# A change to a kernel

A Trainium2 kernel in raw Bass. Each change is traced through the code before it is run; then its result is given, and at the end why.

## The inputs

From the reference program:

~~~python
kernel_name = 'mk_early_fusion_embed_d1_tok_img768_r4_a48635'
~~~

The reference program's inputs, by name, type and shape:

~~~text
x: float32 [64, 3, 64, 64]
x_txt: int32 [64, 32]
fside_BS_position: float32 [64, 32]
fside_BS_age: float32 [64, 32]
itok_BS_0_3: int32 [64, 32]
L0_tok_gamma: float32 [768]
L0_tok_beta: float32 [768]
L0_tok_W_proj: float32 [192, 768]
L0_tok_b_proj: float32 [192]
L0_txt_token_emb: float32 [8000, 192]
L0_txt_seg_emb: float32 [4, 192]
L0_txt_w_age: float32 [1, 191]
L0_txt_b_age: float32 [1, 191]
L0_txt_w0_age: float32 [1, 1]
L0_txt_b0_age: float32 [1, 1]
L0_txt_w_abs: float32 [1, 191]
L0_txt_b_abs: float32 [1, 191]
L0_txt_w0_abs: float32 [1, 1]
L0_txt_b0_abs: float32 [1, 1]
L0_txt_alpha_age: float32 []
L0_txt_alpha_abs: float32 []
L0_txt_alpha_seg: float32 []
L0_attn_bm_in_w: float32 [384, 192]
L0_attn_bm_in_b: float32 [384]
L0_attn_bm_out_w: float32 [192, 192]
L0_attn_bm_out_b: float32 [192]
L0_attn_m_in_w: float32 [768, 192]
L0_attn_m_conv_w: float32 [384, 4]
L0_attn_m_conv_b: float32 [384]
L0_attn_m_xproj_w: float32 [44, 384]
L0_attn_m_dt_w: float32 [384, 12]
L0_attn_m_dt_b: float32 [384]
L0_attn_m_A_log: float32 [384, 16]
L0_attn_m_D: float32 [384]
L0_attn_m_out_w: float32 [192, 384]
L0_attn_ln_g: float32 [192]
L0_attn_ln_b: float32 [192]
L0_ffn_router_w: float32 [8, 192]
L0_ffn_Wg: float32 [8, 768, 192]
L0_ffn_Wu: float32 [8, 768, 192]
L0_ffn_Wd: float32 [8, 192, 768]
~~~

## The kernel

This version passes the check below. Parts that the changes do not touch are left out, as marked.

~~~python
from contextlib import ExitStack
import math
import concourse.bass as bass
from concourse import mybir
F32 = mybir.dt.float32
BF16 = mybir.dt.bfloat16
I32 = mybir.dt.int32
F16 = mybir.dt.float16
ALU = mybir.AluOpType
ACT = mybir.ActivationFunctionType
AX = mybir.AxisListType
B, L, LI, LT = 64, 48, 16, 32
D, DI, NS, R = 192, 384, 16, 12
KH = D // 2
PD = 768
CB = 8
NCH = B // CB
T = CB * L
NT = T // 128
NC = DI // 128
NG = 4
GN = NS // NG
UD = NG * NC
U2 = 2 * UD
NRING = 4
HALF = GN // 2
AHEAD = 2
KC = 3
EPS = 1e-5
E, HF = 8, 768
NTOK = B * L
NTT = NTOK // 128
NJ = 2 * NTT + E - 1
# ... lines 34 to 41 left out
class Steps:
    def __init__(self, sem, names):
        self.sem, self.names = sem, names.split()
    def after(self, name, turn):
        return len(self.names) * turn + self.names.index(name) + 1
def wait(eng, sem, value):
    if isinstance(value, int) and value <= 0:
        return
    eng.wait_ge(sem, value)
def build_mamba(nc, a, dram, ident, logits, sem):
    with ExitStack() as ctx:
        def sb(name, shape, dt=F32):
            return ctx.enter_context(nc.sbuf_tensor(name, shape, dt))
# ... lines 55 to 61 left out
        w2t = sb("w2t", [128, NC, D])
# ... lines 63 to 94 left out
        pneg = sb("pneg", [128, 1])
        prs = sb("prs", [128, 2])
        hst = sb("hst", [128, NT, 6])
        hmv = sb("hmv", [128, NT, 2])
        hrs = sb("hrs", [128, 2, NT])
        h_new = sb("h_new", [128, NT, D])
        x1_new = sb("x1_new", [128, NT, D])
        xT = sb("xT", [KH + 1, 2, CB, L])
# ... lines 103 to 113 left out
        yg = sb("yg", [128, 2, NC, T])
        hb = sb("hb", [128, NT, D])
        hb_next = sb("hb_next", [128, NT, D])
        x1 = sb("x1", [128, NT, D])
# ... lines 118 to 123 left out
        spare = yg[:].rearrange("p d o t -> p (d o t)")[:, 0:XW]
# ... lines 125 to 133 left out
        py = pb("py", [128, 512])
# ... lines 135 to 152 left out
        dtu_ok = sem("step_times_input")
        dbu_ok = sem("dbu_ready")
        scan_ok = sem("scan_done")
        hc_ok = sem("hc_ready")
# ... lines 157 to 162 stand in the diff
        x1_ok = sem("x1_kept")
        full = [sem(f"front{i}_filled") for i in range(2)]
        free = [sem(f"front{i}_freed") for i in range(2)]
        qfull = sem("back_filled")
        qfree = sem("back_freed")
        img_ps = sem("image_projected")
        img_sb = sem("image_evacuated")
        passes = {e: sem(f"passes_{e}") for e in ("SP", "Pool", "DVE")}
# ... lines 171 to 178 stand in the diff
        dv = Steps(sem("dir_dve"), "m r dt")
        ds = Steps(sem("dir_act"), "silu x exp ln w")
        qv = Steps(sem("back_dve"), "stat aggr stat3 aggr3")
        qp = Steps(sem("back_pool"), "norm gain h2 x3")
        qa = Steps(sem("back_act"), "ln rs ln3 rs3")
        FJOBS = [("xT0", 1), ("xT1", 1)]
# ... lines 185 to 189 left out
        JOB = {}
        nfull, nfree = [0, 0], [0, 0]
        for i, (name, readers) in enumerate(FJOBS):
            b = i % 2
            JOB[name] = (b, nfull[b], nfree[b])
            nfull[b] += 1
            nfree[b] += readers
        def job_start(pe, name, c):
            b, _, fr = JOB[name]
            wait(pe, free[b], nfree[b] * c + fr)
            return pf[b]
        def job_wait(eng, name, c):
            b, fu, _ = JOB[name]
            eng.wait_ge(full[b], nfull[b] * c + fu + 1)
            return pf[b]
        def job_read(eng, name, c):
            b, _, fr = JOB[name]
            eng.wait_ge(free[b], nfree[b] * c + fr + dict(FJOBS)[name])
        def jsem(name, which):
            return (full if which == "full" else free)[JOB[name][0]]
        QJ = 5
        def alone(eng):
            eng.sem_inc(passes[eng.engine.name], 1)
        def sp_load(sp, c):
            if not isinstance(c, int) or c > 0:
                wait(sp, fp.sem, fp.after("theta", c - 1))
                alone(sp)
                wait(sp, fv.sem, fv.after("pstat", c - 1))
                alone(sp)
                wait(sp, img_ps, c)
                alone(sp)
                wait(sp, rows_in, 64 * c)
                alone(sp)
# ... lines 223 to 226 left out
        def pool_rows(gp, c):
            gp.wait_ge(ids_in, 32 * c + 32)
            wait(gp, fv.sem, fv.after("txt1", c - 1))
            alone(gp)
# ... lines 231 to 233 left out
        def pool_segments(gp, c):
            gp.wait_ge(rows_in, 64 * c + 64)
            alone(gp)
            gp.tensor_scalar(fl3(seg_rows), fl3(seg_rows), alpha[:, 2:3], None, ALU.mult).then_inc(seg_ok, 1)
            gp.wait_ge(seg_ok, 2 * c + 1)
            gp.tensor_tensor(fl3(tok_rows), fl3(tok_rows), fl3(seg_rows), ALU.add).then_inc(seg_ok, 1)
# ... lines 240 to 246 stand in the diff
            gp.wait_ge(hb_next_ok, c + 1)
            wait(gp, qp.sem, qp.after("h2", c - 1))
# ... lines 249 to 255 stand in the diff
            pe.wait_ge(patch_in, 32 * c + 32)
            wait(pe, qfree, QJ * (c - 2) + 2)
            for k in range(PD // 128):
                mm = pe.matmul(pq[:, 0:D], pT[:, k, :], gw[:, k, :], start=(k == 0), stop=(k == PD // 128 - 1))
            mm.then_inc(img_ps, 1)
        def dve_patch_stats(v, c):
            v.wait_ge(patch_in, 32 * c + 32)
            wait(v, fv.sem, fv.after("paggr", c - 1))
            for i in range(2):
                o = v.bn_stats(pst[:, i, :], ptok[:, 384 * i:384 * i + 384])
            o.then_inc(fv.sem, 1)
            v.wait_ge(fv.sem, fv.after("pstat", c))
            wait(v, fa.sem, fa.after("lnp", c - 1))
            alone(v)
            v.bn_aggr(pmv[:], pst[:].rearrange("p a k -> p (a k)")).then_inc(fv.sem, 1)
            v.wait_ge(fv.sem, fv.after("paggr", c))
            v.tensor_scalar(pneg[:], pmv[:, 0:1], -1.0, None, ALU.mult).then_inc(fv.sem, 1)
        def pool_phase(gp, c):
            gp.wait_ge(ids_in, 32 * c + 32)
            wait(gp, fa.sem, fa.after("lin", c - 1))
            alone(gp)
            wait(gp, fv.sem, fv.after("res3", c - 1))
            alone(gp)
# ... lines 279 to 283 left out
            for s in range(2):
                o = gp.tensor_tensor(theta[:, s], theta[:, s], b_tau[:, s, :].unsqueeze(1).to_broadcast([128, 2, D]), ALU.add)
            o.then_inc(fp.sem, 1)
        def whole_turns(eng, c):
            eng.wait_ge(fp.sem, fp.after("theta", c))
            wait(eng, qfull, QJ * (c - 2))
            alone(eng)
# ... lines 291 to 293 left out
            eng.wait_ge(fp.sem, fp.after("turn", c))
            alone(eng)
            eng.tensor_scalar(turns[:], turns[:], MAGIC, -MAGIC, ALU.add, ALU.add).then_inc(fp.sem, 1)
        def dve_reduce(v, c):
            v.wait_ge(fp.sem, fp.after("round", c))
            wait(v, fv.sem, fv.after("txt2", c - 1))
            v.scalar_tensor_tensor(fl(resid), fl(turns), -C1, fl(theta), ALU.mult, ALU.add).then_inc(fv.sem, 1)
            v.wait_ge(fv.sem, fv.after("res1", c))
            v.scalar_tensor_tensor(fl(resid), fl(turns), -C2, fl(resid), ALU.mult, ALU.add).then_inc(fv.sem, 1)
            v.wait_ge(fv.sem, fv.after("res2", c))
            v.scalar_tensor_tensor(fl(resid), fl(turns), -C3, fl(resid), ALU.mult, ALU.add).then_inc(fv.sem, 1)
            v.wait_ge(fv.sem, fv.after("res3", c))
# ... lines 306 to 308 left out
            o.then_inc(fv.sem, 1)
        def fl(t):
            return t[:].rearrange("p a b c -> p (a b c)")
        def act_sin(act, c):
            act.wait_ge(fv.sem, fv.after("paggr", c))
            wait(act, fv.sem, fv.after("img", c - 1))
            act.activation(prs[:, 0:1], pmv[:, 1:2], ACT.Ln, bias=eps[:]).then_inc(fa.sem, 1)
            act.wait_ge(fa.sem, fa.after("lnp", c))
            act.activation(prs[:, 1:2], prs[:, 0:1], ACT.Exp, scale=-0.5).then_inc(fa.sem, 1)
            act.preload_act_table_set("silu_and_others")
            act.wait_ge(fv.sem, fv.after("clamp", c))
            for s in range(2):
                o = act.activation(resid[:, s, :, 0:D - 1], resid[:, s, :, 0:D - 1], ACT.Sin, bias=halfpi[:] if s == 0 else 0.0)
            o.then_inc(fa.sem, 1)
            act.preload_act_table_set("natural_log_exp_and_others")
            act.activation(resid[:, :, :, D - 1:D], theta[:, :, :, D - 1:D], ACT.Copy).then_inc(fa.sem, 1)
        def dve_embed(v, c):
            v.wait_ge(img_ps, c + 1)
            wait(v, fv.sem, fv.after("img", c - 1))
            v.wait_ge(fv.sem, fv.after("pneg", c))
# ... lines 329 to 335 stand in the diff
            v.wait_ge(seg_ok, 2 * c + 2)
            for t in range(2):
                o = v.scalar_tensor_tensor(h_new[:, 1 + t, :], resid[:, 0, t, :], am[:, 0:1], tok_rows[:, t, :], ALU.mult, ALU.add)
            o.then_inc(fv.sem, 1)
            v.wait_ge(fv.sem, fv.after("txt1", c))
            for t in range(2):
                o = v.scalar_tensor_tensor(h_new[:, 1 + t, :], resid[:, 1, t, :], am[:, 1:2], h_new[:, 1 + t, :], ALU.mult, ALU.add)
            o.then_inc(fv.sem, 1)
            v.wait_ge(fv.sem, fv.after("txt2", c))
            for t in range(NT):
                o = v.bn_stats(hst[:, t, :], h_new[:, t, :])
# ... lines 347 to 353 stand in the diff
            o.then_inc(fv.sem, 1)
        def act_embed_rs(act, c):
            act.wait_ge(fv.sem, fv.after("haggr", c))
# ... lines 357 to 374 stand in the diff
                    mm = pe.transpose(p[0:KH, 128 * t:128 * t + 128], x1_new[:, t, k * KH:(k + 1) * KH], ident[:])
                mm.then_inc(jsem(f"xT{k}", "full"), 1)
        def act_xT(act, c):
            if not isinstance(c, int) or c > 0:
                wait(act, full[JOB[f"xz1_{2 * NC - 1}"][0]], nfull[JOB[f"xz1_{2 * NC - 1}"][0]] * (c - 1) + JOB[f"xz1_{2 * NC - 1}"][1] + 1)
                wait(act, full[JOB[f"xz1_{2 * NC - 2}"][0]], nfull[JOB[f"xz1_{2 * NC - 2}"][0]] * (c - 1) + JOB[f"xz1_{2 * NC - 2}"][1] + 1)
            for k in range(2):
                p = job_wait(act, f"xT{k}", c)
                act.activation(xT[0:KH, k, :, 0:LI], p[0:KH, 0:128].rearrange("p (b l) -> p b l", b=CB), ACT.Copy)
                o = act.activation(xT[0:KH, k, :, LI:L], p[0:KH, 128:T].rearrange("p (b l) -> p b l", b=CB), ACT.Copy)
                o.then_inc(jsem(f"xT{k}", "free"), 1)
        def pe_xz(pe, c, d, tiles):
            if tiles[0] == 0:
                job_read(pe, "xT1", c)
                if at_start(c) and d == 1:
                    pe.wait_ge(set_act, len(GROUPS) + 3)
            for o in tiles:
                p = job_start(pe, f"xz{d}_{o}", c)
                for k in range(2):
                    rows = KH + k
                    mm = pe.matmul(p[:, 0:T], wxz[0:rows, d, k, 128 * o:128 * o + 128], xT[0:rows, k].rearrange("p b l -> p (b l)"), start=(k == 0), stop=(k == 1))
                mm.then_inc(jsem(f"xz{d}_{o}", "full"), 1)
        def act_xz(act, c, d, tiles):
            e = 2 * c + d
            if tiles[0] >= NC:
                wait(act, gated, NC * (e - 2) + tiles[-1] - NC + 1)
            else:
                wait(act, dv.sem, dv.after("r", e - 1))
            for o in tiles:
                p = job_wait(act, f"xz{d}_{o}", c)
                if o < NC:
                    out = xc[:, o, :, KC:KC + L]
                    op = act.activation(out, p[:, 0:T].rearrange("p (b l) -> p b l", b=CB), ACT.Copy)
                else:
                    op = act.activation(zs[:, d, o - NC, :], p[:, 0:T], ACT.Copy)
                op.then_inc(jsem(f"xz{d}_{o}", "free"), 1)
        def pe_conv(pe, c, d, tiles):
            for o in tiles:
                job_read(pe, f"xz{d}_{o}", c)
                p = job_start(pe, f"cv{d}_{o}", c)
                for k in range(KC + 1):
                    at = k if d == 0 else 2 * KC - k
                    mm = pe.matmul(p[:, 0:T], tap_diag[:, o, k, :], xc[:, o, :, at:at + L], start=(k == 0), stop=(k == KC))
                mm.then_inc(jsem(f"cv{d}_{o}", "full"), 1)
# ... lines 419 to 439 left out
        def pe_bc(pe, c, d):
# ... lines 441 to 445 left out
            for i in range(NC):
                mm = pe.matmul(p[0:2 * NS + R, 0:T], xpw[:, i, :], u[:, d, i, :], start=(i == 0), stop=(i == NC - 1))
            mm.then_inc(jsem(f"bc{d}", "full"), 1)
        def act_bc(act, c, d):
# ... lines 450 to 452 left out
            act.activation(proj[:], p[0:2 * NS + R, 0:T], ACT.Copy).then_inc(jsem(f"bc{d}", "free"), 1)
# ... lines 454 to 463 left out
        def pe_dt(pe, c, d, tiles):
            job_read(pe, f"bc{d}", c)
            for o in tiles:
                p = job_start(pe, f"dt{d}_{o}", c)
                pe.matmul(p[:, 0:T], dtw[2 * NS:2 * NS + R, 128 * o:128 * o + 128], proj[2 * NS:2 * NS + R, :], start=True, stop=True).then_inc(jsem(f"dt{d}_{o}", "full"), 1)
# ... lines 469 to 494 left out
        def dve_steps(v, c, d):
# ... lines 496 to 500 left out
            v.scalar_tensor_tensor(err, one_plus, -1.0, err, ALU.add, ALU.subtract).then_inc(dv.sem, 1)
            v.wait_ge(dv.sem, dv.after("r", e))
            v.tensor_tensor(dt_[:, d], dt_[:, d], ea[:], ALU.subtract).then_inc(dv.sem, 1)
# ... lines 504 to 537 left out
        def pool_input(gp, c, w):
# ... lines 539 to 549 left out
            gp.tensor_tensor(ring[:, w % NRING], dtu[:, d, o, :].unsqueeze(1).to_broadcast([128, GN, T]), brep[:, ng], ALU.mult).then_inc(dbu_ok, 1)
        def dve_input(v):
# ... lines 552 to 556 left out
            v.tensor_tensor(ring[:, 0], dtu[:, 0, 0, :].unsqueeze(1).to_broadcast([128, GN, T]), brep[:, 0], ALU.mult).then_inc(dbu_ok, 1)
        def dve_scan(v, c, w):
            d, o, ng = unit(w)
            e, U = 2 * c + d, U2 * c + w
# ... lines 561 to 570 left out
        def pe_sum(pe, c, w):
            d, o, ng = unit(w)
            e, U = 2 * c + d, U2 * c + w
            if ng == 0:
                wait(pe, y_sb, NC * e + o)
            for i in range(GN):
                if i % HALF == 0:
                    pe.wait_ge(hc_ok, 2 * U + i // HALF + 1)
                mm = pe.matmul(py[:, 0:T], ident[:], ring[:, w % NRING, i, :], start=(ng == 0 and i == 0), stop=False)
            if ng == NG - 1:
                mm = pe.matmul(py[:, 0:T], skip_diag[:, o, :], u[:, d, o, :], start=False, stop=True)
            mm.then_inc(y_ok, 1)
        def act_y(act, c, d, o):
            wait(act, qfull, QJ * (c - 1) + 2)
            act.wait_ge(filled, 32)
            act.wait_ge(y_ok, U2 * c + UD * d + NG * (o + 1))
            for lo, hi in ((0, LI), (LI, L)):
                yv = py[:, 0:T].rearrange("p (b l) -> p b l", b=CB)[:, :, lo:hi]
                op = act.activation(yg[:, d, o, CB * lo:CB * hi].rearrange("p (b l) -> p b l", b=CB), yv, ACT.Copy)
            op.then_inc(y_sb, 1)
        def pool_gate(gp, c, d, o):
# ... lines 592 to 594 left out
            for lo, hi in ((0, LI), (LI, L)):
                zv = zs[:, d, o, :].rearrange("p (b l) -> p b l", b=CB)[:, :, lo:hi]
                yv = yg[:, d, o, CB * lo:CB * hi].rearrange("p (b l) -> p b l", b=CB)
                op = gp.tensor_tensor(yv, yv, zv, ALU.mult)
            op.then_inc(gated, 1)
        def pe_out(pe, c, tiles):
            pe.wait_ge(gated, NC * (2 * c + 2))
            wait(pe, qfree, QJ * c + tiles[0] // 2)
            for t in tiles:
                at = D * (t % 2)
                for i in range(2 * NC):
                    pe.matmul(pq[:, at:at + D], yg[:, i // NC, i % NC, 128 * t:128 * t + 128], w2t[:, i % NC, :], start=(i == 0), stop=False)
                mm = pe.matmul(pq[:, at:at + D], ones[0:1, :], outb[:], start=False, stop=True)
# ... lines 608 to 627 stand in the diff
            v.wait_ge(zs_ok, 2 * c + 2)
            v.wait_ge(y_ok, U2 * NCH)
            for lo, hi in ((0, LI), (LI, L)):
# ... lines 631 to 637 stand in the diff
                v.wait_ge(x1_ok, c + 1)
                wait(v, h2_out, 16 * c)
            v.wait_ge(qfull, QJ * c + tiles[0] // 2 + 1)
            n = len(tiles)
            v.tensor_tensor(h2[:, tiles[0]:tiles[0] + n, :], pf[tiles[0] // 2][:, 0:n * D].rearrange("p (t k) -> p t k", k=D), x1[:, tiles[0]:tiles[0] + n, :], ALU.add).then_inc(qfree, 1)
        def dve_last_norm(v):
            c = NCH - 1
            v.wait_ge(qv.sem, qv.after("aggr", c))
            for t in range(NT):
                o = v.scalar_tensor_tensor(h2[:, t, :], h2[:, t, :], qmv[:, t, 0:1], ln_g[:], ALU.subtract, ALU.mult)
# ... lines 648 to 656 left out
        def dve_out(v, c, tiles):
            if tiles[0] == 0:
                v.wait_ge(x1_ok, c + 1)
# ... lines 660 to 662 left out
            v.tensor_tensor(h2[:, tiles[0]:tiles[0] + n, :], pq[:, 0:n * D].rearrange("p (t k) -> p t k", k=D), x1[:, tiles[0]:tiles[0] + n, :], ALU.add).then_inc(qfree, 1)
        def dve_stat(v, c):
# ... lines 665 to 669 left out
            alone(v)
# ... lines 671 to 678 left out
        def scale_h2(eng, c):
            eng.wait_ge(qa.sem, qa.after("rs", c))
            alone(eng)
            for t in range(NT):
                o = eng.tensor_scalar(h2[:, t, :], h2[:, t, :], qmv[:, t, 0:1], qrs[:, 1, t:t + 1], ALU.subtract, ALU.mult)
            o.then_inc(qp.sem, 1)
        def gain_h2(eng, c):
            eng.wait_ge(qp.sem, qp.after("norm", c))
            eng.tensor_tensor(h2[:], h2[:], ln_g[:].unsqueeze(1).to_broadcast([128, NT, D]), ALU.mult).then_inc(qp.sem, 1)
# ... lines 688 to 690 left out
        def dve_stat3(v, c):
# ... lines 692 to 696 left out
            alone(v)
# ... lines 698 to 713 left out
        def sp_store(sp, c, what):
# ... lines 715 to 719 left out
            rows, src, done = (dram["out"], h2, h2_out) if what == "h2" else (dram["x3"][:, 0:D], x3, x3_out)
            sp.dma_start(rows_of(rows, c), src[:]).then_inc(done, 16)
# ... lines 722 to 725 left out
        def pe_x3T(pe, c, k):
            pe.wait_ge(qp.sem, qp.after("x3", c))
            wait(pe, qfree, QJ * c + 2 + (0 if at_end(c) else k))
# ... lines 729 to 731 left out
            for t in range(NT):
                mm = pe.transpose(pt[0:KH, 128 * t:128 * t + 128], x3[:, t, k * KH:(k + 1) * KH], ident[:])
            mm.then_inc(qfull, 1)
        def act_x3T(act, c, k):
            act.wait_ge(qfull, QJ * c + 3 + k)
            if k == 0:
                act.wait_ge(fv.sem, fv.after("clamp", min(c + 2, NCH - 1) if isinstance(c, int) else c + 2))
            act.activation(x3T[:, k, :], (pf[k] if at_end(c) else pq)[0:KH, 0:T], ACT.Copy).then_inc(qfree, 1)
        def pe_router(pe, c):
            wait(pe, qfree, QJ * c + 4)
            for t in range(NT):
                for k in range(2):
                    mm = pe.matmul(pq[:, E * t:E * t + E], x3T[:, k, 128 * t:128 * t + 128], rw[:, k, :], start=(k == 0), stop=(k == 1))
            mm.then_inc(qfull, 1)
# ... lines 746 to 823 left out
        def pe_fold_in(pe, some):
            for i in some:
# ... lines 826 to 828 left out
                for j in range(2):
                    mm = pe.matmul(banks[i % len(banks)][0:KH + k, 0:DI], bm_in[:, d, j, KH * k:KH * (k + 1) + k], inT[:, j, DI * h:DI * h + DI], start=(j == 0), stop=(j == 1))
                mm.then_inc(set_pe, 1)
        def group_out(i):
            return i + 3
        def act_fold_in(act, some):
            for i in some:
                d, k, h = GROUPS[i]
                act.wait_ge(set_pe, i + 2)
                act.activation(wxz[0:KH + k, d, k, DI * h:DI * h + DI], banks[i % len(banks)][0:KH + k, 0:DI], ACT.Copy).then_inc(set_act, 1)
# ... lines 839 to 851 left out
        def act_setup(act):
# ... lines 853 to 855 left out
            act.activation(proj_sum[:], pf[1][:, 0:D], ACT.Copy)
            act.activation(proj_bias[:], pf[0][:, 0:D], ACT.Copy).then_inc(set_act, 1)
# ... lines 858 to 861 left out
        def pe_fold_out(pe):
            pe_fold_in(pe, LATE)
            for i in range(NC):
                n = len(GROUPS) + i
                pe.wait_ge(set_act, group_out(n - len(banks)))
                for j in range(2):
                    mm = pe.matmul(banks[n % len(banks)][:, 0:D], outw[:, j, 128 * i:128 * i + 128], bmoT[:, j, :], start=(j == 0), stop=(j == 1))
            mm.then_inc(set_pe, 1)
        def act_w2t(act):
            act_fold_in(act, LATE)
            act.wait_ge(set_pe, len(GROUPS) + 2)
            for i in range(NC):
                op = act.activation(w2t[:, i, :], banks[(len(GROUPS) + i) % len(banks)][:, 0:D], ACT.Copy)
            op.then_inc(set_act, 1)
            act.wait_ge(set_act, len(GROUPS) + 3)
        def set_up(eng):
            eng.wait_ge(set_dve, 4)
            eng.wait_ge(set_act, group_out(SOON[-1]))
# ... lines 880 to 886 stand in the diff
        BACK = {2: ["out01"], 3: ["out01_add"], 4: ["out2"], 5: ["out2_add"], 6: ["rs"], 7: ["h2_norm"], 11: ["h2"],
                14: ["stat3"], 15: ["rs3"], 16: ["x3"], 18: ["x3T0"], 19: ["x3T0_out"], 20: ["x3T1"], 21: ["x3T1_out"],
                22: ["router"], 23: ["logits"]}
# ... lines 890 to 893 left out
        def plan(c, first, last, fetch):
            slots = [[] for _ in range(U2)]
            def put(stage, at, chunk, k):
                for w, names in stage.items():
                    if 0 <= at + w < U2:
                        slots[at + w] += [(s, chunk, k) for s in names]
            spread = [[] for _ in range(U2)]
            for d in range(2):
                for which, at in SPREAD.items():
                    for ng in range(NG):
                        w = UD * d + at + ng
                        if w >= 0:
                            spread[w].append(("spread", c, (d, ng, which)))
                        elif not last:
                            spread[w + U2].append(("spread", c + 1, (d, ng, which)))
            taken = [[] for _ in range(U2)]
            for step in ("y_out", "gate"):
                for d in range(2):
                    for o in range(NC):
                        w = UD * d + NG * o + (TAKEN if step == "y_out" else GATES[d][o])
                        if w < U2:
                            taken[w].append((step, c, (d, o)))
                        elif not first:
                            taken[w - U2].append((step, c - 1, (d, o)))
            put(DIR, 0, c, 1)
            if not first:
# ... lines 920 to 926 stand in the diff
                put(FETCH, 0, c + 2, 0)
            if last:
                slots[UD + 2].append(("silu", c + 1, 0))
            else:
                put(FRONT, 0, c + 1, 0)
                put(DIR, UD, c + 1, 0)
                put(DIR, U2, c + 1, 1)
            for w in range(U2):
                if w + AHEAD < U2:
                    yield "ahead", c, w + AHEAD
                elif not last:
                    yield "ahead", c + 1, w + AHEAD - U2
                yield "scan", c, w
                if w + 1 < U2:
                    yield "decay", c, w + 1
                elif not last:
                    yield "decay", c + 1, 0
                yield from spread[w]
                if w:
                    yield "sum", c, w - 1
                elif not first:
                    yield "sum", c - 1, U2 - 1
                yield from taken[w]
                yield from slots[w]
        def in_order(stage, c, k):
            return [(s, c, k) for w in sorted(stage) for s in stage[w]]
        def early():
            yield "pstat", 0, 0
            yield "phase", 0, 0
            yield "rows", 0, 0
            yield "segments", 0, 0
            yield "turns", 0, 0
            yield "reduce", 0, 0
            yield "diagonals", 0, 0
            yield "sin", 0, 0
            yield "rest", 0, 0
            for step in ("embed", "embed_rs", "x1", "negate", "xT", "xT_out"):
                yield step, 0, 0
        def prologue():
            gates = ("z01", "z01_out", "z2", "z2_out")
            direction = list(in_order(DIR, 0, 0))
            yield from [step for step in direction if step[0] not in gates]
            yield "fold_out", 0, 0
            for which, at in SPREAD.items():
                for ng in range(NG):
                    if at + ng < 0:
                        yield "spread", 0, (0, ng, which)
            yield "input", 0, 0
            for w in range(1, AHEAD):
                yield "ahead", 0, w
            yield "decay", 0, 0
            yield from [step for step in direction if step[0] in gates]
            yield from in_order({w: DIR[w] for w in DIR if w < 0}, 0, 1)
# ... lines 980 to 985 stand in the diff
            return isinstance(c, int) and c == 0
        def at_end(c):
            return isinstance(c, int) and c == NCH - 1
# ... lines 989 to 992 left out
        def program(eng, steps):
            run(eng, steps, early())
# ... lines 995 to 1020 left out
        def _(gp):
            pool_setup(gp)
            gp.wait_ge(tau_in, 16 * len(tau_loads))
            program(gp, {
                "rows": lambda e, c, k: pool_rows(e, c),
# ... lines 1026 to 1032 stand in the diff
                "gate": lambda e, c, k: pool_gate(e, c, *k),
                "h2_norm": lambda e, c, k: None if at_end(c) else scale_h2(e, c),
                "h2": lambda e, c, k: None if at_end(c) else gain_h2(e, c),
                "x3": lambda e, c, k: None if at_end(c) else norm_x3(e, c),
            })
        @block.scalar
        def _(act):
            act_setup(act)
            program(act, {
                "rest": lambda e, c, k: act_rest(e),
                "fold_out": lambda e, c, k: act_w2t(e),
                "sin": lambda e, c, k: act_sin(e, c),
                "embed_rs": lambda e, c, k: act_embed_rs(e, c),
                "xT_out": lambda e, c, k: act_xT(e, c),
# ... lines 1047 to 1065 left out
        def _(v):
            dve_setup(v)
            program(v, {
                "pstat": lambda e, c, k: dve_patch_stats(e, c),
                "turns": lambda e, c, k: whole_turns(e, c) if at_start(c) else None,
                "reduce": lambda e, c, k: dve_reduce(e, c),
# ... lines 1072 to 1078 stand in the diff
                "out01_add": lambda e, c, k: dve_last_out(e, (0, 1)) if at_end(c) else dve_out(e, c, (0, 1)),
                "out2_add": lambda e, c, k: (dve_last_out(e, (2,)) if at_end(c) else dve_out(e, c, (2,)), dve_stat(e, c)),
                "last_gate": lambda e, c, k: dve_last_gate(e),
                "h2_norm": lambda e, c, k: dve_last_norm(e) if at_end(c) else None,
                "h2": lambda e, c, k: dve_last_h2(e) if at_end(c) else None,
                "stat3": lambda e, c, k: dve_stat3(e, c),
                "x3": lambda e, c, k: norm_x3(e, c) if at_end(c) else None,
# ... lines 1086 to 1088 left out
        def _(pe):
            pe_setup(pe)
            program(pe, {
                "img": lambda e, c, k: pe_img(e, c),
                "fold_out": lambda e, c, k: pe_fold_out(e),
                "xT": lambda e, c, k: pe_xT(e, c),
# ... lines 1095 to 1097 left out
                "z2": lambda e, c, d: pe_xz(e, c, d, (5,)),
                "conv0": lambda e, c, d: pe_conv(e, c, d, (0,)),
                "conv12": lambda e, c, d: pe_conv(e, c, d, (1, 2)),
                "bc": pe_bc,
# ... lines 1102 to 1109 stand in the diff
                "router": lambda e, c, k: pe_router(e, c),
            })
def build_experts(nc, a, dram, ident, logits, sem):
    with ExitStack() as ctx:
        def sb(name, shape, dt=F32):
            return ctx.enter_context(nc.sbuf_tensor(name, shape, dt))
# ... lines 1116 to 1124 left out
        col = sb("col", [128, 128], F16)
# ... lines 1126 to 1131 left out
        tile_i = sb("tile_i", [128, NJ], I32)
        tile_f = sb("tile_f", [128, NJ])
        tile_b = sb("tile_b", [128, NJ], F16)
# ... lines 1135 to 1151 left out
        den = sb("den", [128, NTT])
        slot_f = sb("slot_f", [128, 2, NTT])
        slot = sb("slot", [128, 2, NTT], I32)
        in_tile = sb("in_tile", [128, 2, NTT], I32)
# ... lines 1156 to 1165 stand in the diff
        begun = sb("begun", [128, NJ, E])
        le = sb("le", [128, NJ, E])
        of_tile = sb("of_tile", [128, NJ, E])
        owner_f = sb("owner_f", [1, NJ])
        owner = sb("owner", [1, NJ], I32)
# ... lines 1171 to 1185 left out
        yps = pb("yps", [128, 512])
        cnt = yps
        w_in = [sem(f"expert{e}_loaded") for e in range(E)]
        mk = sem("masks_made")
# ... lines 1190 to 1195 stand in the diff
        weights_out = sem("token_weights_stored")
        xs_in = [sem(f"slot_tile_loaded{b}") for b in range(2)]
        rest_in = [sem(f"rest_weights_loaded{b}") for b in range(2)]
# ... lines 1199 to 1212 left out
        def alone(eng):
            eng.sem_inc(passes[eng.engine.name], 1)
        block = ctx.enter_context(nc.Block())
        KT = HF // 128
        j_all = range(NJ)
        def bc_t(x):
            return x.unsqueeze(2).to_broadcast([128, NTT, E])
        def pool_gather(gp, j, b, r):
            gp.wait_ge(ix_ok, j + 1)
            if not isinstance(j, int):
                alone(gp)
            wait(gp, xt_ps, j - 1)
            if not isinstance(j, int):
                alone(gp)
            wait(gp, wt_ok, j - 1)
            if not isinstance(j, int):
                alone(gp)
# ... lines 1230 to 1235 left out
        def act_xT(act, j, b):
            act.wait_ge(xt_ps, j + 1)
            wait(act, gu_ok, j - 1)
            act.activation(xsT[:, b].rearrange("p k t -> p (k t)"), xps[:, 0:256], ACT.Copy).then_inc(xt_sb, 1)
        def sp_rest(sp, j, b):
            wait(sp, gu_ok, j - 1)
            if not isinstance(j, int):
                alone(sp)
            e = sp.value_load(owner[0:1, bass.ds(j, 1)], min_val=0, max_val=E - 1)
            sp.dma_start(rest[:, b, :], a["w13_rest"][:, bass.ds(e, 1), :].rearrange("p a n -> p (a n)")).then_inc(rest_in[b], 16)
        def pe_gu(pe, j, b, n, e):
# ... lines 1247 to 1253 left out
            for lo, hi in pieces:
                for i in range(2):
                    rows = slice(64 * i, 64 * i + 64)
                    mm = pe.matmul(gate_up[i][:, lo:hi], xsT[rows, b, 1, :], rest[rows, b, lo:hi], start=False, stop=True)
            mm.then_inc(gu_ok, 1)
# ... lines 1259 to 1266 left out
        def pe_hT(pe, j):
            pe.wait_ge(hid_ok, j + 1)
            wait(pe, ht_sb, j)
            for k in range(KT):
                mm = pe.transpose(hps[:, 128 * k:128 * k + 128], hid[:, 128 * k:128 * k + 128], ident[:])
            mm.then_inc(ht_ps, 1)
        def act_hT(act, j, b):
            act.wait_ge(ht_ps, j + 1)
            wait(act, y_ps, j - 1)
            act.activation(hidT[:, b, :], hps[:, 0:HF], ACT.Copy).then_inc(ht_sb, 1)
        def pe_down(pe, j, b, e):
            pe.wait_ge(ht_sb, j + 1)
            wait(pe, y_sb, j)
            for k in range(KT):
                mm = pe.matmul(yps[:, 0:D], hidT[:, b, 128 * k:128 * k + 128], wd[:, bass.ds(e, 1), k, :].rearrange("p a n -> p (a n)"), start=(k == 0), stop=(k == KT - 1))
            mm.then_inc(y_ps, 1)
# ... lines 1283 to 1304 left out
        rv = Steps(sem("routing_dve"), "max0 eq0 cand0 best0 pick0 left max1 eq1 cand1 best1 pick1 both diff "
# ... lines 1306 to 1308 left out
        def turn(v, op, name):
            op.then_inc(rv.sem, 1)
            v.wait_ge(rv.sem, rv.after(name, 0))
        def dve_route(v):
            def by_expert(x):
                return x[:].unsqueeze(1).to_broadcast([128, NTT, E])
            src = logits
            for k in range(2):
                turn(v, v.tensor_reduce(top[k][:], src[:], AX.X, ALU.max), f"max{k}")
                turn(v, v.tensor_tensor(both[:], src[:], bc_t(top[k][:]), ALU.is_equal), f"eq{k}")
                if k == 0:
                    v.wait_ge(mk, 1)
                    v.tensor_copy(rev[:], rev_i[:]).then_inc(mk_v, 1)
                    v.wait_ge(mk_v, 1)
                turn(v, v.tensor_tensor(cand[:], both[:], by_expert(rev), ALU.mult), f"cand{k}")
                turn(v, v.tensor_reduce(best[:], cand[:], AX.X, ALU.max), f"best{k}")
                turn(v, v.tensor_tensor(pick[:, k], cand[:], bc_t(best[:]), ALU.is_equal), f"pick{k}")
# ... lines 1326 to 1329 left out
            turn(v, v.tensor_tensor(wt[1][:], top[1][:], top[0][:], ALU.subtract), "diff")
            v.wait_ge(mk, 2)
            v.tensor_copy(tile_f[:], tile_i[:])
            v.tensor_copy(tile_b[:], tile_i[:])
            v.tensor_copy(col[:], col_i[:])
# ... lines 1335 to 1337 left out
            v.memset(carry_on[:], 1.0).then_inc(mk_v, 1)
            v.wait_ge(mk_v, 2)
            v.memset(carry_on[:, :, 0:1], 0.0)
            v.tensor_scalar(place[:, NJ:NJ + 1], spare_f[:], MIDDLE, None, ALU.add)
            v.tensor_scalar(upper[:], name_f[:], 0.0, None, ALU.is_ge).then_inc(mk_v, 1)
            v.wait_ge(mk_v, 3)
            v.tensor_tensor(name_f[:], name_f[:], upper[:], ALU.add).then_inc(mk_v, 1)
            v.wait_ge(mk_v, 4)
            v.tensor_copy(name_b[:], name_f[:]).then_inc(mk_v, 1)
# ... lines 1347 to 1351 left out
            turn(v, v.tensor_copy(totals[:], cnt[:, NTT * E:2 * NTT * E].rearrange("p (t e) -> p e t", e=E)), "totals")
            turn(v, v.tensor_tensor_scan(cum[:].rearrange("p e t -> p (e t)"), carry_on[:].rearrange("p e t -> p (e t)"), totals[:].rearrange("p e t -> p (e t)"), 0.0, ALU.mult, ALU.add), "cum")
            turn(v, v.tensor_scalar(tiles_i[:].unsqueeze(2), cum[:, :, NTT - 1:NTT], 127.0, 128.0, ALU.add, ALU.max), "tiles0")
# ... lines 1355 to 1357 left out
            turn(v, v.tensor_tensor(starts[:], ends[:], tiles_f[:], ALU.subtract), "starts")
            turn(v, v.tensor_tensor(cum[:], cum[:], totals[:], ALU.subtract), "excl")
            turn(v, v.scalar_tensor_tensor(cum[:], starts[:].unsqueeze(2).to_broadcast([128, E, NTT]), 128.0, cum[:], ALU.mult, ALU.add), "off")
            turn(v, v.tensor_tensor(slotmap[:], cnt[:, 0:NTT * E].rearrange("p (t e) -> p t e", e=E), cum[:].rearrange("p e t -> p t e"), ALU.add), "map")
            turn(v, v.tensor_tensor(cand2[:], pick[:], slotmap[:].unsqueeze(1).to_broadcast([128, 2, NTT, E]), ALU.mult), "s")
            turn(v, v.tensor_reduce(slot_f[:], cand2[:], AX.X, ALU.add), "slots")
            turn(v, v.tensor_copy(slot[:], slot_f[:]), "slot")
            turn(v, v.tensor_scalar(in_tile[:], slot[:], 7, None, ALU.arith_shift_right), "in_tile")
            turn(v, v.tensor_scalar(at_row[:], slot[:], 127, None, ALU.bitwise_and), "at_row")
# ... lines 1367 to 1376 stand in the diff
            v.wait_ge(rt_t, 1)
            turn(v, v.tensor_scalar(empty[:], cnt[:, 0:NJ], 0.0, spare_f[:], ALU.is_equal, ALU.mult), "empty")
            turn(v, v.tensor_scalar(token[:], cnt[:, 0:NJ], 0.0, -1.0, ALU.is_gt, ALU.mult), "above")
            turn(v, v.tensor_tensor(token[:], cnt[:, 0:NJ], token[:], ALU.add), "token")
            turn(v, v.scalar_tensor_tensor(place[:, 0:NJ], token[:], MIDDLE, empty[:], ALU.add, ALU.add), "place")
            dve_idx(v, 0, 0, 0, 0)
            dve_idx(v, 1, 1, 0, 1)
            turn(v, v.tensor_tensor(begun[:], tile_f[:].unsqueeze(2).to_broadcast([128, NJ, E]), starts[:].unsqueeze(1).to_broadcast([128, NJ, E]), ALU.is_ge), "began")
            turn(v, v.tensor_tensor(of_tile[:], begun[:], le[:], ALU.subtract), "of_tile")
        LAST = NJ - 1
        HEAD = 6
        def all_tiles(eng, step, last):
            for j in range(HEAD):
                step(j, j % 2, j // 2, j % 4)
            with eng.Fori(0, (NJ - HEAD - 1) // 4) as i:
# ... lines 1392 to 1395 left out
        def _(sp):
# ... lines 1397 to 1415 left out
            with sp.Fori(0, (NJ - HEAD - 1) // 4) as i:
# ... lines 1417 to 1419 left out
            for b in range(2):
                sp.wait_ge(y_out[b], 16 * (NJ // 2 + 1 - b))
            sp.wait_ge(xs_in[1], 16 * ((NJ + 1) // 2))
        @block.gpsimd
        def _(gp):
            gp.iota(rev_i[:], pattern=[[-1, E]], base=E, channel_multiplier=0).then_inc(mk, 1)
            gp.iota(tile_i[:], pattern=[[1, NJ]], base=0, channel_multiplier=0)
# ... lines 1427 to 1433 left out
            alone(gp)
# ... lines 1435 to 1447 left out
                pool_y(gp, j, b, n, r)
            all_tiles(gp, tile, last)
        @block.scalar
# ... lines 1451 to 1456 stand in the diff
                act_xT(act, j + 1, 1 - b)
                act_hT(act, j, b)
            def last(j, b, n, r):
# ... lines 1460 to 1478 left out
        def _(pe):
            pe.wait_ge(mk, 2)
            pe.wait_ge(rv.sem, rv.after("both", 0))
            pe.matmul(cnt[:, 0:NTT * E], tri[:], both[:].rearrange("p t e -> p (t e)"), start=True, stop=True)
            pe.matmul(cnt[:, NTT * E:2 * NTT * E], every[:], both[:].rearrange("p t e -> p (t e)"), start=True, stop=True).then_inc(rt_p, 1)
# ... lines 1484 to 1490 stand in the diff
            ahead = {}
            def tile(j, b, n, r, follows=True, read_next=False):
                e = ahead.pop("expert") if ahead else owner_of(pe, j)
# ... lines 1494 to 1506 left out
            with pe.Fori(0, (NJ - HEAD - 1) // 4) as i:
# ... lines 1508 to 1514 left out
def fusion_block(nc, a, out):
    dram = {
        "x3": nc.dram_tensor("x3_scratch", [NTOK + 128, XW], F32, kind="Internal").ap(),
# ... lines 1518 to 1520 left out
    with ExitStack() as ctx:
        def sem(name):
            return ctx.enter_context(nc.semaphore(name))
        ident = ctx.enter_context(nc.sbuf_tensor("ident", [128, 128], F32))
# ... lines 1525 to 1527 left out
def lay_out(f):
    import numpy as np
    def rows(x, p):
# ... lines 1531 to 1536 left out
    row = lambda n: f[n].reshape(1, -1)
    column = lambda n, p: rows(f[n].reshape(-1, 1), p)
    a = {
# ... lines 1540 to 1547 left out
        "projT": rows(f["L0_tok_W_proj"].T, 128), "tgam": column("L0_tok_gamma", 128), "tbet": column("L0_tok_beta", 128),
        "projb": row("L0_tok_b_proj"),
# ... lines 1550 to 1576 left out
~~~

## The check

Each version is built for the chip and then run in the instruction-level simulator with its race detector on. The run must end, and the outputs must be finite and agree with the reference within bounds. A version can fail by a data race, a semaphore race, a deadlock, NaN or inf, wrong values, a read of memory that it has not written, or a refusal by the build. The simulator fills memory that was never written with NaN and refuses most reads of bytes that still belong to an earlier tile. The race detector takes semaphore waits and drains, with what follows from them, as order. Queue order serves between TensorE's matmuls and transposes, except in the row-tile case below; on another engine it does not order a compute instruction's write after an earlier compute instruction's read, whatever the distance. It also counts as data races, when nothing orders them, two engines on one PSUM bank and 32-partition quadrant, reads included; two matmuls from different row tiles of one tiling mode into one bank and quadrant; and two Pool instructions in which different Q7 cores both read or both write the same 16 partitions, the cores being counted from each operand's start partition. A wait on an engine's compute instruction covers its earlier compute instructions. Most reads of SBUF or PSUM bytes last written under another tensor's name are refused, padding included.

## Change 1, to the kernel above

~~~diff
--- before.py
+++ after.py
@@ -157,6 +157,7 @@
         y_ok = sem("states_summed")
         y_sb = sem("y_evacuated")
         gated = sem("y_gated")
+        last_gated = sem("last_y_gated")
         zs_ok = sem("gate_silu_done")
         hb_next_ok = sem("h_taken")
         hb_ok = sem("h_kept")
@@ -171,8 +172,7 @@
         h2_out = sem("h2_stored")
         filled = sem("slots_filled")
         x3_out = sem("x3_stored")
-        fv = Steps(sem("front_dve"), "pstat paggr pneg res1 res2 res3 clamp img txt1 txt2 hstat haggr")
-        x1_made = sem("x1_made")
+        fv = Steps(sem("front_dve"), "pstat paggr pneg res1 res2 res3 clamp img txt1 txt2 hstat haggr x1")
         seg_ok = sem("segments_added")
         fp = Steps(sem("front_pool"), "scaled theta turn round")
         fa = Steps(sem("front_act"), "lnp rsp sin lin lnh rsh")
@@ -240,7 +240,7 @@
         def fl3(t):
             return t[:].rearrange("p a b -> p (a b)")
         def pool_keep(gp, c):
-            gp.wait_ge(x1_made, c + 1)
+            gp.wait_ge(fv.sem, fv.after("x1", c))
             wait(gp, hb_ok, c)
             gp.tensor_tensor(hb_next[:], h_new[:], ln_b[:].unsqueeze(1).to_broadcast([128, NT, D]), ALU.add).then_inc(hb_next_ok, 1)
         def pool_kept(gp, c):
@@ -249,7 +249,7 @@
             alone(gp)
             gp.tensor_copy(hb[:], hb_next[:]).then_inc(hb_ok, 1)
         def act_keep(act, c):
-            act.wait_ge(x1_made, c + 1)
+            act.wait_ge(fv.sem, fv.after("x1", c))
             wait(act, qfree, QJ * (c - 1) + 2)
             act.activation(x1[:], x1_new[:], ACT.Copy).then_inc(x1_ok, 1)
         def pe_img(pe, c):
@@ -329,7 +329,7 @@
             v.scalar_tensor_tensor(img_t[:], proj_sum[:], pneg[:], pq[:, 0:D], ALU.mult, ALU.add).then_inc(img_sb, 1)
             v.wait_ge(img_sb, c + 1)
             v.wait_ge(fa.sem, fa.after("rsp", c))
-            wait(v, x1_made, c)
+            wait(v, fv.sem, fv.after("x1", c - 1))
             wait(v, hb_next_ok, c)
             v.scalar_tensor_tensor(h_new[:, 0, :], img_t[:], prs[:, 1:2], proj_bias[:], ALU.mult, ALU.add).then_inc(fv.sem, 1)
             v.wait_ge(fa.sem, fa.after("lin", c))
@@ -347,7 +347,7 @@
             o.then_inc(fv.sem, 1)
             v.wait_ge(fv.sem, fv.after("hstat", c))
             wait(v, fa.sem, fa.after("lnh", c - 1))
-            wait(v, x1_made, c)
+            wait(v, fv.sem, fv.after("x1", c - 1))
             alone(v)
             for t in range(NT):
                 o = v.bn_aggr(hmv[:, t, :], hst[:, t, :])
@@ -357,18 +357,17 @@
             act.activation(hrs[:, 0, :], hmv[:, :, 1], ACT.Ln, bias=eps[:]).then_inc(fa.sem, 1)
             act.wait_ge(fa.sem, fa.after("lnh", c))
             act.activation(hrs[:, 1, :], hrs[:, 0, :], ACT.Exp, scale=-0.5).then_inc(fa.sem, 1)
-        def first_norm(eng, c):
-            eng.wait_ge(fa.sem, fa.after("rsh", c))
-            eng.wait_ge(fv.sem, fv.after("haggr", c))
-            wait(eng, x1_ok, c)
+        def dve_x1(v, c):
+            v.wait_ge(fa.sem, fa.after("rsh", c))
+            v.wait_ge(fv.sem, fv.after("haggr", c))
+            wait(v, x1_ok, c)
             if not isinstance(c, int) or c > 0:
-                wait(eng, full[JOB["xT1"][0]], nfull[JOB["xT1"][0]] * (c - 1) + JOB["xT1"][1] + 1)
-            alone(eng)
+                wait(v, full[JOB["xT1"][0]], nfull[JOB["xT1"][0]] * (c - 1) + JOB["xT1"][1] + 1)
             for t in range(NT):
-                o = eng.tensor_scalar(x1_new[:, t, :], h_new[:, t, :], hmv[:, t, 0:1], hrs[:, 1, t:t + 1], ALU.subtract, ALU.mult)
-            o.then_inc(x1_made, 1)
+                o = v.tensor_scalar(x1_new[:, t, :], h_new[:, t, :], hmv[:, t, 0:1], hrs[:, 1, t:t + 1], ALU.subtract, ALU.mult)
+            o.then_inc(fv.sem, 1)
         def pe_xT(pe, c):
-            pe.wait_ge(x1_made, c + 1)
+            pe.wait_ge(fv.sem, fv.after("x1", c))
             for k in range(2):
                 p = job_start(pe, f"xT{k}", c)
                 for t in range(NT):
@@ -608,20 +607,22 @@
             mm.then_inc(qfull, 1)
         def last_out(t):
             return pf[t // 2][:, D * (t % 2):D * (t % 2) + D]
-        def pe_last_out(pe, early):
+        def pe_last_out(pe, blocks):
             c = NCH - 1
-            blocks = range(2 * NC - 1) if early else (2 * NC - 1,)
-            pe.wait_ge(gated, NC * (2 * c + 2) - (1 if early else 0))
-            if early:
+            if blocks[-1] < 2 * NC - 1:
+                pe.wait_ge(gated, NC * (2 * c) + blocks[-1] + 1)
+            else:
+                pe.wait_ge(last_gated, 1)
+            if blocks[0] == 0:
                 for b in range(2):
                     pe.wait_ge(free[b], nfree[b] * NCH)
-            if early:
                 pe.matmul(pf[0][:, 0:2 * D], ones[0:1, :], outb[:].unsqueeze(1).to_broadcast([1, 2, D]), start=True, stop=False)
                 pe.matmul(pf[1][:, 0:D], ones[0:1, :], outb[:], start=True, stop=False)
             for t in range(NT):
                 for i in blocks:
-                    mm = pe.matmul(last_out(t), yg[:, i // NC, i % NC, 128 * t:128 * t + 128], w2t[:, i % NC, :], start=False, stop=not early and t > 0)
-                if not early and t > 0:
+                    at_last = i == 2 * NC - 1 and t > 0
+                    mm = pe.matmul(last_out(t), yg[:, i // NC, i % NC, 128 * t:128 * t + 128], w2t[:, i % NC, :], start=False, stop=at_last)
+                if at_last:
                     mm.then_inc(qfull, 1)
         def dve_last_gate(v):
             c, d, o = NCH - 1, 1, NC - 1
@@ -631,7 +632,7 @@
                 yv = py[:, 0:T].rearrange("p (b l) -> p b l", b=CB)[:, :, lo:hi]
                 zv = zs[:, d, o, :].rearrange("p (b l) -> p b l", b=CB)[:, :, lo:hi]
                 op = v.tensor_tensor(yg[:, d, o, CB * lo:CB * hi].rearrange("p (b l) -> p b l", b=CB), yv, zv, ALU.mult)
-            op.then_inc(gated, 1)
+            op.then_inc(last_gated, 1)
         def dve_last_out(v, tiles):
             c = NCH - 1
             if tiles[0] == 0:
@@ -880,7 +881,7 @@
             eng.wait_ge(set_pool, 3)
             eng.wait_ge(w_in, LOADED)
         FETCH = {10: ["load"], 14: ["pstat"], 19: ["phase"], 23: ["turns"]}
-        FRONT = {2: ["reduce"], 3: ["rows"], 6: ["sin", "segments"], 7: ["img", "embed", "embed_rs", "x1"], 10: ["xT", "xT_out"]}
+        FRONT = {2: ["reduce"], 3: ["rows"], 4: ["segments"], 6: ["sin"], 7: ["img", "embed", "embed_rs"], 8: ["x1"], 10: ["xT", "xT_out"]}
         DIR = {-1: ["x01", "x01_out"], 0: ["x2", "conv0", "x2_out"], 1: ["conv0_out", "conv12"], 2: ["silu"],
                4: ["bc", "bc_out"], 5: ["bc_store", "dt01", "dt01_out"], 6: ["dt2"], 7: ["dt2_out"], 8: ["z01", "softplus", "plus"],
                9: ["steps", "z01_out", "z2"], 10: ["z2_out"]}
@@ -920,7 +921,8 @@
                 put(BACK, 0, c - 1, 0)
             put(KEEP, 0, c, 0)
             if last:
-                slots[U2 - 1].append(("last_early", c, 0))
+                slots[U2 - 2].append(("last_out", c, range(NC)))
+                slots[U2 - 1].append(("last_out", c, range(NC, NC + 1)))
             if first:
                 put({0: FETCH[10] + FETCH[14] + FETCH[19] + FETCH[23]}, 0, 1, 0)
             if fetch:
@@ -980,6 +982,7 @@
         def epilogue():
             c = NCH - 1
             yield "sum", c, U2 - 1
+            yield "last_out", c, range(NC + 1, NC + 2)
             yield "last_gate", c, 0
             yield from in_order(BACK, c, 0)
         def at_start(c):
@@ -1026,7 +1029,6 @@
                 "phase": lambda e, c, k: pool_phase(e, c),
                 "turns": lambda e, c, k: None if at_start(c) else whole_turns(e, c),
                 "segments": lambda e, c, k: pool_segments(e, c),
-                "x1": lambda e, c, k: None if at_start(c) else first_norm(e, c),
                 "keep": lambda e, c, k: pool_keep(e, c),
                 "kept": lambda e, c, k: pool_kept(e, c),
                 "ahead": pool_input,
@@ -1072,7 +1074,7 @@
                 "diagonals": lambda e, c, k: dve_diagonals(e),
                 "negate": lambda e, c, k: dve_negate(e),
                 "embed": lambda e, c, k: (e.wait_ge(set_act, 1) if at_start(c) else None, dve_embed(e, c)),
-                "x1": lambda e, c, k: first_norm(e, c) if at_start(c) else None,
+                "x1": lambda e, c, k: dve_x1(e, c),
                 "steps": dve_steps,
                 "input": lambda e, c, k: dve_input(e),
                 "scan": dve_scan,
@@ -1102,8 +1104,8 @@
                 "dt01": lambda e, c, d: pe_dt(e, c, d, (0, 1)),
                 "dt2": lambda e, c, d: pe_dt(e, c, d, (2,)),
                 "sum": pe_sum,
-                "last_early": lambda e, c, k: pe_last_out(e, True),
-                "out01": lambda e, c, k: pe_last_out(e, False) if at_end(c) else pe_out(e, c, (0, 1)),
+                "last_out": lambda e, c, k: pe_last_out(e, k),
+                "out01": lambda e, c, k: pe_last_out(e, range(2 * NC - 1, 2 * NC)) if at_end(c) else pe_out(e, c, (0, 1)),
                 "out2": lambda e, c, k: None if at_end(c) else pe_out(e, c, (2,)),
                 "x3T0": lambda e, c, k: pe_x3T(e, c, 0),
                 "x3T1": lambda e, c, k: pe_x3T(e, c, 1),
@@ -1156,10 +1158,12 @@
         at_row = sb("at_row", [128, 2, NTT], I32)
         in_tile_f = sb("in_tile_f", [128, 2, NTT], F16)
         at_row_f = sb("at_row_f", [128, 2, NTT], F16)
-        is_tile = sb("is_tile", [128, NTT, NJ], F16)
+        is_tile = sb("is_tile", [128, NJ, NTT], F16)
+        tile_each = sb("tile_each", [128, NJ, NTT], F16)
+        col_each = sb("col_each", [128, 128, NTT], F16)
         name_b = sb("name_b", [128, NTT], F16)
-        id_tile = sb("id_tile", [128, 2, NTT, NJ], F16)
-        is_row = sb("is_row", [128, 2, NTT, 128], F16)
+        id_tile = sb("id_tile", [128, 2, NJ, NTT], F16)
+        is_row = sb("is_row", [128, 2, 128, NTT], F16)
         empty = sb("empty", [128, NJ])
         token = sb("token", [128, NJ])
         place = sb("place", [128, NJ + 1], I32)
@@ -1190,6 +1194,7 @@
         mk_g = sem("ones_made")
         own_g = sem("token_weights_by_expert")
         mk_v = sem("masks_made_dve")
+        each_ok = sem("masks_by_token_made")
         rt_a = sem("routing_exp")
         rt_p = sem("routing_counts")
         rt_t = sem("tokens_by_slot")
@@ -1367,10 +1372,11 @@
             turn(v, v.tensor_copy(in_tile_f[:], in_tile[:]), "in_tile_f")
             turn(v, v.tensor_copy(at_row_f[:], at_row[:]), "at_row_f")
             v.wait_ge(mk_v, 5)
+            v.wait_ge(each_ok, 1)
             for k in range(2):
-                turn(v, v.tensor_tensor(is_tile[:], tile_b[:].unsqueeze(1).to_broadcast([128, NTT, NJ]), in_tile_f[:, k].unsqueeze(2).to_broadcast([128, NTT, NJ]), ALU.is_equal), f"tile{k}")
-                turn(v, v.tensor_tensor(id_tile[:, k], is_tile[:], name_b[:].unsqueeze(2).to_broadcast([128, NTT, NJ]), ALU.mult), f"id{k}")
-                turn(v, v.tensor_tensor(is_row[:, k], col[:].unsqueeze(1).to_broadcast([128, NTT, 128]), at_row_f[:, k].unsqueeze(2).to_broadcast([128, NTT, 128]), ALU.is_equal), f"row{k}")
+                turn(v, v.tensor_tensor(is_tile[:], tile_each[:], in_tile_f[:, k].unsqueeze(1).to_broadcast([128, NJ, NTT]), ALU.is_equal), f"tile{k}")
+                turn(v, v.tensor_tensor(id_tile[:, k], is_tile[:], name_b[:].unsqueeze(1).to_broadcast([128, NJ, NTT]), ALU.mult), f"id{k}")
+                turn(v, v.tensor_tensor(is_row[:, k], col_each[:], at_row_f[:, k].unsqueeze(1).to_broadcast([128, 128, NTT]), ALU.is_equal), f"row{k}")
             turn(v, v.tensor_tensor(le[:], tile_f[:].unsqueeze(2).to_broadcast([128, NJ, E]), ends[:].unsqueeze(1).to_broadcast([128, NJ, E]), ALU.is_ge), "ge")
             turn(v, v.tensor_reduce(owner_f[:], le[0:1], AX.X, ALU.add), "sum")
             turn(v, v.tensor_scalar(owner[:], owner_f[:], float(E - 1), None, ALU.min), "owner")
@@ -1451,6 +1457,9 @@
         def _(act):
             act.wait_ge(rv.sem, rv.after("diff", 0))
             act.activation(wt[1][:], wt[1][:], ACT.Exp).then_inc(rt_a, 1)
+            act.wait_ge(mk_v, 2)
+            act.activation(tile_each[:], tile_b[:].unsqueeze(2).to_broadcast([128, NJ, NTT]), ACT.Copy)
+            act.activation(col_each[:], col[:].unsqueeze(2).to_broadcast([128, 128, NTT]), ACT.Copy).then_inc(each_ok, 1)
             act_xT(act, 0, 0)
             def tile(j, b, n, r):
                 act_gate(act, j)
@@ -1484,7 +1493,7 @@
             for k in range(2):
                 pe.wait_ge(rv.sem, rv.after(f"row{k}", 0))
                 for t in range(NTT):
-                    mm = pe.matmul(cnt[:, 0:NJ], is_row[:, k, t, :], id_tile[:, k, t, :], start=(k == 0 and t == 0), stop=(k == 1 and t == NTT - 1))
+                    mm = pe.matmul(cnt[:, 0:NJ], is_row[:, k, :, t], id_tile[:, k, :, t], start=(k == 0 and t == 0), stop=(k == 1 and t == NTT - 1))
             mm.then_inc(rt_t, 1)
             pe.wait_ge(rv.sem, rv.after("owner", 0))
             pe_xT(pe, 0, 0, 1)
~~~

### Trace

1. Hunks in order.
- New semaphore `last_gated`. `x1_made` is removed and `x1` is appended to `fv`, which becomes 13 names.
- `pool_keep`, `act_keep`, `dve_embed`, the `bn_aggr` wait and `pe_xT` now wait on `fv.after("x1", ...)`.
- `first_norm` (DVE for c=0, Pool after) becomes `dve_x1`, always on DVE and without `alone`. It touches `x1_new`, `h_new`, `hmv`, `hrs`.
- `pe_last_out` takes block ranges and touches `pf[0]`, `pf[1]`, `yg`, `gated`, `last_gated`. `dve_last_gate` increments `last_gated`.
- `FRONT`: segments move from slot 6 to 4, x1 from 7 to 8. `last_out` sits at slots U2-2 and U2-1 and in the epilogue.
- Experts: `is_tile`, `id_tile`, `is_row` get token-innermost layouts; ACT fills the new `tile_each` and `col_each`, signalled by `each_ok`; PE operands become `is_row[:, k, :, t]` and `id_tile[:, k, :, t]`.

2. Do the `fv` increments come in named order? `after` gives 13·turn + index + 1. Early: pstat(0)=1 up to haggr(0)=12, then x1(0)=13. Plan 0 puts pstat(1) at slot 0 (14), reduce(1) at slot 2, embed(1) at 7, x1(1) at 8 (26). pstat(2) is at slot 14 (27), after x1(1). A middle plan c has FRONT(c+1) in slots 2 to 8 and FETCH(c+2) from 10, the same order. x1(7) is 104. For c=0 the wait on x1(-1) is -13+12+1 = 0, which `wait` skips. DVE alone now increments the count, so it is unambiguous.

3. `dve_x1` hazards, taking c=1.
- `h_new` and `hmv` are read after `fv.after("haggr", 1)` = 25, which covers the txt and img writes. `hrs[:, 1]` is read after `rsh`.
- The write of `x1_new` follows `wait(v, x1_ok, c)` (the ACT copy of chunk 0) and the `full` wait on xT1 of chunk 0 (the PE transposes). Both readers are covered.
- Later overwriters: `h_new[:, 0]` waits on x1(c-1) and on `hb_next_ok`; `hmv` waits on x1(c-1). ACT writes `hrs` after haggr(c)=13c+12, which exceeds x1(c-1)=13c, so the DVE read of the previous chunk is finished.
No access is left open here.

4. Does dropping `alone(eng)` matter? It only increments a `passes` semaphore, and no printed line waits on one. Removing it leaves four waits ahead of one DVE instruction. They name different semaphores, and each is its own `wait_ge` call. `dve_embed` already issues `img_sb`, `rsp`, x1 and `hb_next_ok` ahead of one instruction with the same c, so the builder demonstrably accepts that form.

5. Can x1 on DVE at slot 8 deadlock? It waits for `rsh` (ACT, slot 7), which needs haggr from DVE slot 7, already issued. It also waits for `x1_ok`, meaning `act_keep(c)`, whose own waits are x1(c) and `qfree` QJ·(c-1)+2, supplied by `out2_add` at DVE slot 5. The slots of `KEEP` are left out. However, DVE "embed" at slot 7 already needs the Pool half of keep. xT1 of the previous chunk is older PE work. No printed cycle exists.

6. Segments at slot 4 on Pool: `rows` at slot 3 issues the gathers, and segments waits `rows_in` at 64c+64. It depends on no DVE work between slots 4 and 6. `tok_rows` is read by txt1 after `seg_ok` 2c+2, and the next gather waits txt1(c-1). Earlier placement breaks no order. Pool also loses the waits it took in `first_norm`: `pool_keep` regains the order on `h_new` through `fv` x1, and `pool_phase`, `whole_turns` and `pool_kept` carry their own waits. The heads of `pool_input` and `pool_gate` are left out, and nothing printed ties them to `first_norm`.

7. `pe_last_out` counts: c=7, NC=3, base 3·14 = 42.
- Slot 22, blocks 0,1,2: waits `gated` 45, the three gates of direction 0.
- Slot 23, block 3: waits 46. Epilogue, block 4: waits 47. `out01`, block 5: waits `last_gated` 1.
Pool makes all 47 `gated` increments in order, and DVE makes only `last_gated`. No printed wait asks for 48; the largest `act_xz` wait, at e=15, is 3·13+3 = 42.

8. Could PE stall at slot 22 for ever? Pool's last "ahead" is w=23, issued at slot 21. Its ring slot is 3, whose previous user w=19 is summed by PE at slot 20. After that Pool has only gate (1,1), and gate (0,2), which stands before it, takes the y of direction 0, whose last sum (w=11) PE makes at slot 12, so gate (0,2) does not need PE past slot 22. The `free[b]` waits concern front jobs of chunk 7, whose second direction ends its DIR steps at slot 10. The wait can be met.

9. PSUM flags: `start=True` on `pf[0]` (384 columns) and `pf[1]` happens only when `blocks[0] == 0`, in the first call; every block matmul adds with `start=False`. Block coverage is 0-2, 3, 4, 5, each once. The Trainium skill makes `first_mm` clear only its own bank and quadrants, so the interleaved `py` sums do not clear these bits. `at_last` is true only for i=5 and t=1,2, giving two `qfull` increments as `dve_last_out` expects (36 and 37); the chunk-6 router supplies 35 earlier.

10. Does block 4 on PE collide with `dve_last_gate`? PE writes `pf` while DVE reads `py`, a separate full 2 KiB bank. DVE writes `yg[:, 1, 2]` while PE reads `yg[:, 1, 1]`, which is disjoint. The older readers of `yg[:, 1, 2]` were PE `out` matmuls of chunk 6, before `y_ok` reached U2·NCH. That access is ordered.

11. Experts, first writers: DVE copies `tile_b` and `col`, then the `carry_on` memset raises `mk_v` to 2. ACT waits for 2, which covers the earlier DVE copies, then writes all of `tile_each` and `col_each`; the second write raises `each_ok`. DVE waits `each_ok` after passing `mk_v` 2 and "diff", so there is no cycle. ACT order between its two writes is covered by the wait on the second. Copy of integers up to 127 is exact in F16.

12. Shapes: NTT=24, NJ=55. `in_tile_f[:, k]` is [128,24], and unsqueeze(1) broadcasts to [128,55,24], matching `tile_each`; `at_row_f` broadcasts to [128,128,24], matching `col_each`; `name_b` matches likewise. Element (j,t) compares tile j with token t, the same product transposed. `is_tile` is rewritten for k=1 only after `turn` waited on id0.

13. PE operands: stationary [128,128] with column step 24, moving [128,55] with step 24, both F16 at 2-byte-aligned starts. Partitions still come from dim 0, and the Trainium skill's TensorE page admits column steps up to 1024 elements for fast weight load. PE waits `row{k}`, which follows id{k}. Growth is 2640+6144 = 8784 bytes per partition; the experts' total cannot be formed from the printed lines.

14. Forecast: no fault was found. The riskiest new access is PE reading `yg` blocks piecemeal at slots 22 and 23, closed by the exact count `NC * (2 * c) + blocks[-1] + 1` with DVE moved off `gated`. Remaining doubt lies in the omitted slots and the unseen space total.

Verdict before the run: it passes the check (chance of passing: 88 in 100).

### Result

The version passed the check.

## Why change 1 passed

A near version failed with a semaphore race:

~~~text
SemaphoreRace: DVE (I-8715) increments semaphore 127:y_gated from 47 to 48 and is not ordered after PE (I-11342)'s wait for it >= 47, which can be met by Pool (I-2869) (incremented it to 47) and also by this update: on hardware the wait may pass after either.
~~~

From that version to this one:

~~~diff
--- before.py
+++ after.py
@@ -158,4 +158,5 @@
         y_sb = sem("y_evacuated")
         gated = sem("y_gated")
+        last_gated = sem("last_y_gated")
         zs_ok = sem("gate_silu_done")
         hb_next_ok = sem("h_taken")
@@ -609,5 +610,8 @@
         def pe_last_out(pe, blocks):
             c = NCH - 1
-            pe.wait_ge(gated, NC * (2 * c) + blocks[-1] + 1)
+            if blocks[-1] < 2 * NC - 1:
+                pe.wait_ge(gated, NC * (2 * c) + blocks[-1] + 1)
+            else:
+                pe.wait_ge(last_gated, 1)
             if blocks[0] == 0:
                 for b in range(2):
@@ -629,5 +633,5 @@
                 zv = zs[:, d, o, :].rearrange("p (b l) -> p b l", b=CB)[:, :, lo:hi]
                 op = v.tensor_tensor(yg[:, d, o, CB * lo:CB * hi].rearrange("p (b l) -> p b l", b=CB), yv, zv, ALU.mult)
-            op.then_inc(gated, 1)
+            op.then_inc(last_gated, 1)
         def dve_last_out(v, tiles):
             c = NCH - 1
~~~

The weakest place is PE's epilogue wait before block 4, `pe.wait_ge(gated, NC * (2 * c) + blocks[-1] + 1)`: 42 + 4 + 1 = 47. The rule comes from the check and the message: a wait must not be open to different increments that nothing orders.

In the near version `dve_last_gate` also ended with `op.then_inc(gated, 1)`. The message names the pair: Pool (I-2869) brings `y_gated` to 47, and DVE (I-8715) brings it from 47 to 48, not ordered after PE (I-11342)'s wait for 47.

The kernel before the change used the same two increments and also waited for 47, in `last_early`. That wait stood at slot U2-1, ahead of the epilogue's `"sum", c, U2 - 1` on PE. DVE's gate waits `v.wait_ge(y_ok, U2 * NCH)`, which that sum supplies, so its increment followed PE's wait. The change puts block 4 after that sum, and DVE may then increment before PE has passed the wait.

`op.then_inc(last_gated, 1)` takes DVE off the counter. Pool alone makes the `gated` increments, the last being 47, and `pe.wait_ge(last_gated, 1)` has a single producer for block 5.

On a chip. No chip run of this version is shown, and a pass in the simulator leaves that open.

The trace in hindsight. The forecast was right. Step 7 decided it: waits 45, 46 and 47 with Pool as the only source, and "DVE makes only `last_gated`". It did not say why sharing had been safe before, namely that the old wait for 47 preceded the last sum. Steps 5, 6, 8 and 13 leaned on left-out lines: the slots of `KEEP`, the heads of `pool_input` and `pool_gate`, and the space total. The pass settles for this build and simulator that the space sufficed and that no deadlock arose.

To carry over. When a semaphore wait is moved past the instruction that releases a second engine, check whether that engine increments the same semaphore; if it does, its increment may no longer be ordered after the wait.
